# A change to a kernel

A Trainium2 kernel in raw Bass. Each change is traced through the code before it is run; then its result is given, and at the end why.

## The inputs

From the reference program:

~~~python
kernel_name = 'mk_seq_preln_d2_jaxref_r8_ba61b9'
~~~

The reference program's inputs, by name, type and shape:

~~~text
L0_attn_x: float32 [4, 1024, 128]
L0_attn_wq: float32 [128, 128]
L0_attn_bq: float32 [128]
L0_attn_wk: float32 [128, 128]
L0_attn_bk: float32 [128]
L0_attn_wv: float32 [128, 128]
L0_attn_bv: float32 [128]
L0_attn_wo: float32 [128, 128]
L0_attn_bo: float32 [128]
L0_ffn_Wqkv: float32 [6, 128, 3072]
L0_ffn_q_scale: float32 [6, 64]
L0_ffn_k_scale: float32 [6, 64]
L0_ffn_Wo: float32 [6, 1024, 128]
L0_ffn_ln_g: float32 [6, 128]
L0_ffn_ln_b: float32 [6, 128]
L0_ffn_W1: float32 [6, 128, 682]
L0_ffn_b1: float32 [6, 682]
L0_ffn_W2: float32 [6, 341, 128]
L0_ffn_b2: float32 [6, 128]
L1_attn_W_Q: float32 [128, 128]
L1_attn_W_K: float32 [128, 128]
L1_attn_W_V: float32 [128, 128]
L1_attn_W_O: float32 [128, 128]
L1_ffn_g1: float32 [128]
L1_ffn_g2: float32 [128]
L1_ffn_Wq: float32 [128, 128]
L1_ffn_Wkc: float32 [32, 128]
L1_ffn_Wvc: float32 [32, 128]
L1_ffn_Wo: float32 [128, 128]
L1_ffn_Wr: float32 [8, 128]
L1_ffn_expert_bias: float32 [8]
L1_ffn_sW1: float32 [128, 128]
L1_ffn_sW2: float32 [128, 128]
L1_ffn_sW3: float32 [128, 128]
L1_ffn_eW1: float32 [8, 128, 128]
L1_ffn_eW2: float32 [8, 128, 128]
L1_ffn_eW3: float32 [8, 128, 128]
~~~

## The kernel

This version passes the check below. Parts that the changes do not touch are left out, as marked.

~~~python
from contextlib import ExitStack
import numpy as np
import concourse.bass as bass
from concourse import mybir
F32 = mybir.dt.float32
F32R = mybir.dt.float32r
BF16 = mybir.dt.bfloat16
U32 = mybir.dt.uint32
ACT = mybir.ActivationFunctionType
ALU = mybir.AluOpType
AX = mybir.AxisListType
P = 128
D = 128
BATCH, SEQ = 4, 1024
TILES = SEQ // P
NT = BATCH * TILES
BANK = 512
CHUNKS = SEQ // BANK
TPB = BANK // P
HEADS_PER_UNIT = 4
ROWS = P // HEADS_PER_UNIT
MASKED = -1.0e30
DEPTH, LHEADS, LDIM, WINDOW = 6, 16, 64, 32
INNER = LHEADS * LDIM
FF = int(D * 4 * 2 / 3)
QK_SCALE = 8.0
WPT = P // WINDOW
HPC = BANK // LDIM
PAIRS = LHEADS // 2
TABLES = 2
FBLOCKS = [(k, min(P, FF - k)) for k in range(0, FF, P)]
DHEADS, DDIM = 4, 32
EXPERTS = 8
CONST_WIDTH = 3 * P + 4 * WINDOW + EXPERTS
class Engine:
    def __init__(self, queue, semaphore):
        self.queue, self.semaphore, self.count, self.passed = queue, semaphore, 0, {}
    def wait(self, *events):
        for event in events:
            if isinstance(event, list):
                self.wait(*event)
            elif event is not None and self.passed.get(event[0].name, 0) < event[1]:
                self.passed[event[0].name] = event[1]
                self.queue.wait_ge(event[0], event[1])
    def do(self, instruction, *events, signal=True):
        self.wait(*events)
        made = instruction(self.queue)
        if not signal:
            return None
        self.count += 1
        made.then_inc(self.semaphore, 1)
        return self.semaphore, self.count
    def dma(self, out, in_, channel, *events):
        self.wait(*events)
        channel.count += 16
        self.queue.dma_start(out, in_).then_inc(channel.semaphore, 16)
        return channel.semaphore, channel.count
    def last(self):
        return (self.semaphore, self.count) if self.count else None
class Channel:
    def __init__(self, semaphore):
        self.semaphore, self.count = semaphore, 0
class Ring:
    def __init__(self, views):
        self.views, self.free, self.at = views, [[] for _ in views], -1
    def take(self):
        self.at = (self.at + 1) % len(self.views)
        freed, self.free[self.at] = self.free[self.at], []
        return self.at, self.views[self.at], freed
    def release(self, slot, *events):
        self.free[slot] = list(events)
def weave(main, side, per=1):
    for _ in main:
        for _ in range(per):
            next(side, None)
    for _ in side:
        pass
def chain(*parts):
    for part in parts:
        yield from part
def bcast(ap, axis, n):
    shape = list(ap.shape)
    return ap.unsqueeze(axis).to_broadcast(shape[:axis] + [n] + shape[axis:])
def rotary_constants():
    f = np.float32
    t = np.arange(SEQ, dtype=f)
    theta = f(10000.0) ** (f(-2.0) * np.arange(4, dtype=f) / f(8))
    ang = t[:, None] * theta[None, :]
    cos_a, sin_a = np.repeat(np.cos(ang), 2, -1), np.repeat(np.sin(ang), 2, -1)
    theta = f(1.0) / f(10000.0) ** (np.arange(0, 8, 2, dtype=f) / f(8))
    ang = np.concatenate([t[:, None] * theta[None, :]] * 2, -1)
    cos_c, sin_c = np.cos(ang), np.sin(ang)
    sign = np.array([-1] * 4 + [1] * 4, f)
    small = np.concatenate([cos_a, sin_a * sign, cos_c, sin_c * sign], -1)
    half = np.arange(0, LDIM, 2, dtype=f)
    freqs = t[:, None] * (f(1.0) / f(10000.0) ** (half / f(LDIM)))[None, :]
    base = (half + f(0.4 * LDIM)) / f(1.4 * LDIM)
    power = (t - SEQ // 2) / f(WINDOW // 2)
    scale = base[None, :] ** power[:, None]
    cos, sin = np.cos(freqs), np.sin(freqs)
    local = np.concatenate([cos * scale * f(QK_SCALE), sin * scale * f(QK_SCALE),
                            cos / scale, sin / scale], -1)
    by_tile = lambda a: np.ascontiguousarray(
        a.astype(f).reshape(TILES, P, -1).transpose(1, 0, 2).reshape(P, -1))
    return by_tile(small), by_tile(local)
def mask_constants():
    i = np.arange(P)
    causal_qk = np.where(i[:, None] < i[None, :], MASKED, 0.0)
    q, k = np.arange(WINDOW)[:, None], np.arange(2 * WINDOW)[None, :] - WINDOW
    window = np.where((q < k) | (q > k + WINDOW), MASKED, 0.0)
    first = np.where(k < 0, MASKED, window)
    usual = np.tile(window, (WPT, 1))
    opening = np.concatenate([first] + [window] * (WPT - 1), 0)
    numbers = np.tile(np.arange(EXPERTS), (P, 1))
    return np.concatenate([np.eye(P), causal_qk, causal_qk.T, usual, opening, numbers], 1).astype(np.float32)
def build(nc, ins, out, stages="ABCD"):
    with ExitStack() as whole:
        enter = whole.enter_context
        pe = Engine(nc.tensor, enter(nc.semaphore("tensor_done")))
        act = Engine(nc.scalar, enter(nc.semaphore("scalar_done")))
        dve = Engine(nc.vector, enter(nc.semaphore("vector_done")))
        pool = Engine(nc.gpsimd, enter(nc.semaphore("gpsimd_done")))
        sp = Engine(nc.sync, enter(nc.semaphore("sync_done")))
        def channel(name):
            return Channel(enter(nc.semaphore(f"dma_{name}")))
        def sb(scope, name, shape, dt=F32):
            return scope.enter_context(nc.sbuf_tensor(name, [P] + list(shape), dt))
        def everyone_waits():
            events = [e.last() for e in (pe, act, dve, pool)]
            for e in (pe, act, dve, pool, sp):
                e.wait(*events)
        psum = enter(nc.psum_tensor("psum", [P, 8, BANK], F32))
# ... lines 133 to 165 left out
        def normalise(src, dst, ready, dst_free, rms=False):
# ... lines 167 to 172 left out
            if rms:
                got = dve.do(lambda e: e.tensor_tensor(sd[:, :, 0], mv[:, :, 0], mv[:, :, 0], ALU.mult), got)
                got = dve.do(lambda e: e.tensor_tensor(mv[:, :, 1], mv[:, :, 1], sd[:, :, 0], ALU.add), got)
            eps = eps_rms if rms else eps_ln
            root = act.do(lambda e: e.activation(sd[:, :, 0], mv[:, :, 1], ACT.Sqrt, bias=eps[:, 0:1]), got)
# ... lines 178 to 188 left out
        def transpose_tiles(src, dst, ring, ready, dst_free, evacuate=None, engine=act):
            done = []
            for c in range(CHUNKS):
                slot, bank, freed = ring.take()
                for t in range(TPB):
                    turned = pe.do(lambda e, t=t: e.transpose(
                        bank[:, P * t:P * (t + 1)], src[:, TPB * c + t, :], ident[:, :]),
                        ready, freed, signal=t == TPB - 1)
                move = evacuate or (lambda e, o, i: e.copy(o, i) if engine is act else e.tensor_copy(o, i))
                got = engine.do(lambda e: move(e, dst[:, BANK * c:BANK * (c + 1)], bank), turned, dst_free)
                ring.release(slot, got)
                done.append(got)
            return done
        def transposed_weight(scope, name, source, rows, ring, ch):
            raw = sb(scope, f"{name}_raw", [D])
            turned = sb(scope, name, [rows])
            loaded = sp.dma(raw[0:rows, :], source, ch)
            slot, bank, freed = ring.take()
            t = pe.do(lambda e: e.transpose(bank[:, 0:rows], raw[0:rows, :], ident[0:rows, 0:rows]), loaded, freed)
            got = dve.do(lambda e: e.tensor_copy(turned[:, :], bank[:, 0:rows]), t)
            ring.release(slot, got)
            return turned, got
        class FullAttention:
# ... lines 212 to 253 left out
            def split(self, engine, src, dst, order, ready, freed):
# ... lines 255 to 266 left out
                return end
            def turn(self, src, unit, dst, ready, dst_free, blocks):
                for n in range(blocks):
                    for c in range(CHUNKS):
                        slot, bank, freed = self.side.take()
                        for t in range(TPB):
                            lo = unit * HEADS_PER_UNIT if self.own_keys else n
                            hi = lo + (HEADS_PER_UNIT if self.own_keys else 1)
                            turned = pe.do(lambda e, t=t, lo=lo, hi=hi: e.transpose(
                                bank[:, P * t:P * (t + 1)],
                                src[:, TPB * c + t, lo:hi, :].rearrange("p h w -> p (h w)").bitcast(F32),
                                ident[:, :]), ready, freed, signal=t == TPB - 1)
                        yield n, c, slot, bank, turned
# ... lines 280 to 340 left out
            def unit_second(self, b, unit, state):
# ... lines 342 to 362 left out
                for kt_i in range(TILES):
                    for c in range(CHUNKS):
# ... lines 365 to 368 left out
                        for g in range(HEADS_PER_UNIT):
# ... lines 370 to 385 left out
                            yield
                        waiting.append(group)
                        if len(waiting) > 1:
                            values(waiting.pop(0))
                        yield
                done = values(waiting.pop(0))
                self.kt.release(kslot, got)
                self.q2.release(q2slot, got)
# ... lines 394 to 433 left out
            def first(i):
                if i >= len(order):
                    return
                b, u = order[i]
                if u == 0:
                    yield from prepare(b, states[b])
                yield from att.unit_first(b, u, states[b])
# ... lines 441 to 448 left out
        def mha_stage(name, w_names, biases, rot, causal):
            with ExitStack() as scope:
# ... lines 451 to 502 left out
                        a = dve.do(lambda e: e.tensor_tensor(t1, q, cos(0, 8), ALU.mult), end, free["turn"])
# ... lines 504 to 527 left out
                def conclude(b, state):
# ... lines 529 to 531 left out
                    for c in range(CHUNKS):
# ... lines 533 to 541 left out
                        yield
                    free["xnt2"] = got
                xnt2 = sb(scope, f"{name}_xnt2", [SEQ])
                pipeline(att, prepare, conclude)
                everyone_waits()
        def local_stage():
            kept = nc.dram_tensor("kept_x", (P, NT, D), F32, kind="Internal").ap()
            with ExitStack() as scope:
                def buf(name, shape, dt=F32):
                    return sb(scope, f"b_{name}", shape, dt)
                proj, turns = Ring(banks[0:2]), Ring(banks[2:4])
                score, out_ring, ff_ring = Ring(banks[4:6]), Ring(banks[6:7]), Ring(banks[7:8])
                ch_small = channel("b_small")
                gain, shift_ = buf("gain", [DEPTH]), buf("shift", [DEPTH])
                b1 = buf("b1", [2, len(FBLOCKS), DEPTH])
                b2 = buf("b2", [DEPTH, D])
                qk_scale = buf("qk_scale", [2, DEPTH, LDIM])
                base_table = buf("base_table", [TILES, 4, LDIM // 2])
                with nc.allow_non_contiguous_dma(reason="parameters by feature, a few thousand words"):
                    sp.dma(gain[:, :], ins["L0_ffn_ln_g"].rearrange("l d -> d l"), ch_small)
                    sp.dma(shift_[:, :], ins["L0_ffn_ln_b"].rearrange("l d -> d l"), ch_small)
                    for part in range(2):
                        for n, (lo, size) in enumerate(FBLOCKS):
                            sp.dma(b1[0:size, part, n, :],
                                   ins["L0_ffn_b1"][:, FF * part + lo:FF * part + lo + size].rearrange("l f -> f l"),
                                   ch_small)
                for n, name in enumerate(("L0_ffn_q_scale", "L0_ffn_k_scale")):
                    sp.dma(qk_scale[:, n, :, :].rearrange("p l d -> p (l d)"),
                           ins[name].rearrange("l d -> (l d)").partition_broadcast(P), ch_small)
# ... lines 571 to 576 left out
                w_qk = [buf(f"w_qk{n}", [2 * INNER]) for n in range(2)]
                w1, w2 = buf("w1", [2 * FF]), buf("w2", [len(FBLOCKS), D])
                w_v, w_o = buf("w_v", [INNER]), buf("w_o", [PAIRS, D])
                w_vt = w_v[:, :].rearrange("p (a b) -> p a b", a=PAIRS)
# ... lines 581 to 583 left out
                ch_vo = channel("b_vo")
                layer = [dict() for _ in range(DEPTH)]
                use = {"qk": [None, None], "ff": None, "vo": [None, None], "raw": None,
                       "table": [None] * TABLES}
                def load_layer(l):
                    n, s = l % 2, layer[l]
                    s["qk"] = sp.dma(w_qk[n][:, :], ins["L0_ffn_Wqkv"][l, :, 0:2 * INNER], ch_qk[n], use["qk"][n])
                    sp.dma(w_v[:, :], ins["L0_ffn_Wqkv"][l, :, 2 * INNER:], ch_vo, use["raw"])
                    s["vo_raw"] = sp.dma(w_o[:, :, :], ins["L0_ffn_Wo"][l].rearrange("(c p) d -> p c d", p=P), ch_vo)
                def load_feed_forward(l):
                    full = FF // P
                    sp.dma(w1[:, :], ins["L0_ffn_W1"][l], ch_ff, use["ff"])
                    sp.dma(w2[:, 0:full, :], ins["L0_ffn_W2"][l, 0:full * P, :].rearrange(
                        "(c p) d -> p c d", p=P), ch_ff)
                    layer[l]["ff"] = sp.dma(w2[0:FF - full * P, full, :], ins["L0_ffn_W2"][l, full * P:, :], ch_ff)
                def prepare_layer(l):
                    n, tn, s = l % 2, l % TABLES, layer[l]
                    for k in range(4):
                        for half in (slice(0, LDIM // 2), slice(LDIM // 2, LDIM)):
                            s["table"] = pool.do(lambda e: e.tensor_tensor(
                                table[tn][:, :, k, half], base_table[:, :, k, :],
                                bcast(qk_scale[:, k // 2, l, half], 1, TILES), ALU.mult), use["table"][tn])
                        yield
                    for c in range(PAIRS // 4):
                        slot, bank, freed = turns.take()
                        for p in range(4):
                            lo = (4 * c + p) * P
                            t = pe.do(lambda e: e.transpose(bank[:, P * p:P * (p + 1)], w_v[:, lo:lo + P], ident[:, :]),
                                      s["vo_raw"], freed, signal=p == 3)
                        turned = dve.do(lambda e: e.tensor_copy(
                            w_vt[:, 4 * c:4 * (c + 1), :].rearrange("p a b -> p (a b)"), bank), t)
                        turns.release(slot, turned)
                        yield
                    for odd in range(2):
                        rows = slice(LDIM * odd, LDIM * (odd + 1))
                        for c in range(PAIRS // 4):
                            slot, bank, freed = turns.take()
                            for p in range(4):
                                t = pe.do(lambda e: e.matmul(
                                    bank[:, D * p:D * (p + 1)], w_vt[rows, 4 * c + p, :], w_o[rows, 4 * c + p, :],
                                    start=True, stop=True), turned, freed, signal=p == 3)
                            got = dve.do(lambda e: e.tensor_copy(
                                w_vo[n][:, odd::2, 2 * c:2 * (c + 1), :].rearrange("p g m d -> p m g d"),
                                bank.rearrange("p (m g d) -> p m g d", m=2, g=2)), t, use["vo"][n])
                            turns.release(slot, got)
                            yield
                    use["raw"], s["vo"] = t, got
                flat = x[:, :, :].rearrange("p t d -> p (t d)")
                part = [flat[:, BANK * n:BANK * (n + 1)] for n in range(8)]
                rot = Ring(part[0:6])
                square = Ring(part[6:8])
                cross = Ring([buf(f"cross{n}", [BANK]) for n in range(2)])
                norm = Ring([buf(f"norm{n}", [3, 2 * LHEADS]) for n in range(2)])
                xs = Ring([buf(f"xs{n}", [TILES, D]) for n in range(2)])
                xst = Ring([buf(f"xst{n}", [SEQ]) for n in range(2)])
                xnt = Ring([buf("xnt", [SEQ])])
                q_t = Ring([buf(f"q_t{n}", [PAIRS, P]) for n in range(2)])
                k_t = buf("k_t", [PAIRS, 2, 3, P])
                v_w = buf("v_w", [3 * WPT, 4, D])
                k_ring, v_ring = Ring([0, 1, 2]), Ring([0, 1, 2])
                prob = Ring([buf(f"prob{n}", [2, HPC, WINDOW]) for n in range(3)])
                prob_t = Ring([buf(f"prob_t{n}", [4, P]) for n in range(3)])
                stat = Ring([buf(f"stat{n}", [3, HPC]) for n in range(3)])
                gate = Ring([buf(f"gate{n}", [BANK]) for n in range(1)])
                hidden = Ring([buf(f"hidden{n}", [len(FBLOCKS), BANK]) for n in range(1)])
                ch_xs = [channel(f"b_xs{n}") for n in range(2)]
                z = [pool.do(lambda e: e.memset(k_t[:, :, :, :, :], 0.0))]
                act.wait(z[0])
                dve.wait(z[0])
                ch_kept = channel("b_kept")
                y_ready = []
                for b in range(BATCH):
                    tiles = slice(TILES * b, TILES * (b + 1))
                    y_ready.append([normalise(x[:, tiles, :], y[:, tiles, :], x_loaded[b], None)])
                x_kept = sp.dma(kept, x[:, :, :], ch_kept, x_loaded)
                for e in (dve, act, pool, pe):
                    e.wait(x_kept, y_ready[-1])
                def shifted(b):
                    slot, buffer, freed = xs.take()
                    t0, half, ch = TILES * b, D // 2, ch_xs[slot]
                    rows = y[:, t0:t0 + TILES, :]
                    z = pool.do(lambda e: e.memset(buffer[0:1, 0, half:D], 0.0), freed)
                    sp.dma(buffer[:, :, 0:half], rows[:, :, 0:half], ch, y_ready[b], freed, z)
                    sp.dma(buffer[1:P, :, half:D], rows[0:P - 1, :, half:D], ch)
                    moved = sp.dma(buffer[0:1, 1:TILES, half:D], rows[P - 1:P, 0:TILES - 1, half:D], ch)
                    return slot, buffer, [moved, z]
                batches = {}
                def open_batch(l, b):
                    slot, buffer, loaded = shifted(b)
                    yield
                    yield
                    tslot, turned, freed = xst.take()
                    ready = transpose_tiles(buffer, turned, turns, loaded, freed, engine=dve)
                    xs.release(slot, ready)
                    batches[l, b] = {"xst": turned, "slot": tslot, "ready": ready}
                    yield
                tiles = {}
                def project(l, b, t):
                    s, info = batches[l, b], {"rot": []}
                    tiles[l, b, t] = info
                    nslot, nm, nfreed = norm.take()
                    tab = table[l % TABLES]
                    for c in range(4):
                        slot, bank, freed = proj.take()
                        got = pe.do(lambda e: e.matmul(bank, s["xst"][:, P * t:P * (t + 1)],
                                                       w_qk[l % 2][:, BANK * c:BANK * (c + 1)], start=True, stop=True),
                                    s["ready"], layer[l]["qk"], freed)
                        heads = bank.rearrange("p (h d) -> p h d", h=HPC)
                        sslot, sq, sfreed = square.take()
                        squared = act.do(lambda e: e.activation(sq, bank, ACT.Square), got, sfreed)
                        yield
                        rslot, r, rfreed = rot.take()
                        cslot, x2, cfreed = cross.take()
                        k = 2 * (c // 2)
                        rh, xh = (a.rearrange("p (h d) -> p h d", h=HPC) for a in (r, x2[:, :]))
                        straight = dve.do(lambda e: e.tensor_tensor(
                            rh, heads, bcast(tab[:, t, k, :], 1, HPC), ALU.mult), squared, rfreed, layer[l]["table"])
                        crossed = dve.do(lambda e: e.tensor_tensor(
                            xh, heads, bcast(tab[:, t, k + 1, :], 1, HPC), ALU.mult), cfreed)
                        proj.release(slot, crossed)
                        summed = dve.do(lambda e: e.tensor_reduce(
                            nm[:, 0, HPC * c:HPC * (c + 1)], sq.rearrange("p (h d) -> p h d", h=HPC), AX.X, ALU.add),
                            squared, nfreed)
                        square.release(sslot, summed)
                        half = LDIM // 2
                        for a, o, op in ((0, half, ALU.subtract), (half, 0, ALU.add)):
                            added = pool.do(lambda e: e.tensor_tensor(
                                rh[:, :, a:a + half], rh[:, :, a:a + half], xh[:, :, o:o + half], op), crossed)
                        cross.release(cslot, added)
                        info["rot"].append((rslot, r, added))
                        yield
                    use["qk"][l % 2] = got
                    use["table"][l % TABLES] = crossed
                    root = act.do(lambda e: e.activation(nm[:, 1, :], nm[:, 0, :], ACT.Sqrt), summed)
                    held = dve.do(lambda e: e.tensor_scalar(nm[:, 2, :], nm[:, 1, :], 1e-12, None, ALU.max), root)
                    inv = dve.do(lambda e: e.reciprocal(nm[:, 0, :], nm[:, 2, :]), held)
                    for c, (rslot, r, added) in enumerate(info["rot"]):
                        rh = r.rearrange("p (h d) -> p h d", h=HPC)
                        scaled = pool.do(lambda e: e.tensor_tensor(
# ... lines 723 to 725 left out
                    norm.release(nslot, scaled)
                def turn(l, b, t):
                    s, info = batches[l, b], tiles[l, b, t]
                    qslot, qt, qfreed = q_t.take()
                    kslot, _, kfreed = k_ring.take()
                    vslot, _, vfreed = v_ring.take()
                    for c in range(4):
# ... lines 733 to 754 left out
                        for g in range(4):
                            got = pe.do(lambda e: e.matmul(
                                bank[WINDOW * g:WINDOW * (g + 1), :],
                                s["xst"][:, P * t + WINDOW * w:P * t + WINDOW * (w + 1)],
                                w_vo[l % 2][:, g, :, :].rearrange("p m d -> p (m d)"), start=True, stop=True,
                                tile_position=(0, WINDOW * g)), layer[l]["vo"], freed, signal=g == 3)
                        v = v_w[:, WPT * vslot + w, :, :].rearrange("p m d -> p (m d)")
                        info["v"] = act.do(lambda e: e.copy(v, bank), got, vfreed)
                        proj.release(slot, info["v"])
                        yield
                    use["vo"][l % 2] = got
                    info.update(qslot=qslot, qt=qt, kslot=kslot, vslot=vslot)
                    if t == TILES - 1:
                        xst.release(s["slot"], got)
                def per_head(ap):
                    return bcast(bcast(ap, 1, 2), 3, WINDOW)
                def attend(l, b, t):
                    info = tiles[l, b, t]
                    before = tiles[l, b, t - 1] if t else None
                    mask = opening_mask if t == 0 else window_mask
                    ks, qt = info["kslot"], info["qt"]
                    info["prob"] = []
                    for c in range(2):
                        slot, bank, freed = score.take()
                        halves = bank.rearrange("p (s h k) -> p s h k", s=2, h=HPC)
                        pe.do(lambda e: e.matmul(
                            halves, ident_bf[:, :], bcast(mask.rearrange("p (s k) -> p s k", s=2), 2, HPC),
                            start=True, stop=False, skip_group_check=True),
                              freed, info["q"], info["k"], before and before["k"], signal=False)
                        by_head = bank.rearrange("p (s h k) -> p h s k", s=2, h=HPC)
                        for p in range(4):
                            for w in range(WPT):
                                q = qt[:, 4 * c + p, WINDOW * w:WINDOW * (w + 1)]
                                rows = slice(WINDOW * w, WINDOW * (w + 1))
                                k = k_t[:, 4 * c + p, :, :, :].rearrange("p h s q -> p h (s q)")
                                at = P * ks + WINDOW * (w - 1)
                                if w or (t and ks):
                                    spans = [(at, slice(0, 2))]
                                else:
                                    spans = [(at + WINDOW, slice(1, 2))]
                                    if t:
                                        spans.append((P * 3 - WINDOW, slice(0, 1)))
                                for lo, to in spans:
                                    n = WINDOW * (to.stop - to.start)
                                    got = pe.do(lambda e: e.matmul(
                                        by_head[rows, 2 * p:2 * p + 2, to, :], q, k[:, :, lo:lo + n].rearrange(
                                            "p h (s q) -> p h s q", q=WINDOW),
                                        start=False, stop=True, skip_group_check=True,
                                        tile_position=(0, WINDOW * w)), signal=p == 3 and w == WPT - 1)
                            if p == 1:
                                yield
                        sslot, st, sfreed = stat.take()
                        pslot, pr, pfreed = prob.take()
                        top = dve.do(lambda e: e.tensor_reduce(st[:, 0, :], by_head, AX.XY, ALU.max), got, sfreed)
                        less = dve.do(lambda e: e.tensor_tensor(
                            pr[:, :, :, :], halves, per_head(st[:, 0, :]), ALU.subtract), top, pfreed)
# ... lines 811 to 813 left out
                        total = dve.do(lambda e: e.tensor_reduce(
                            st[:, 1, :], pr[:, :, :, :].rearrange("p s h k -> p h s k"), AX.XY, ALU.add), power)
                        inv = dve.do(lambda e: e.reciprocal(st[:, 2, :], st[:, 1, :]), total)
                        done = pool.do(lambda e: e.tensor_tensor(
                            pr[:, :, :, :], pr[:, :, :, :], per_head(st[:, 2, :]), ALU.mult), inv)
                        stat.release(sslot, done)
                        info["prob"].append((pslot, pr, done))
                        yield
                    q_t.release(info["qslot"], got)
                    if before:
                        k_ring.release(before["kslot"], got)
                    if t == TILES - 1:
                        k_ring.release(ks, got)
                def combine(l, b, t):
                    info = tiles[l, b, t]
                    before = tiles[l, b, t - 1] if t else None
                    oslot, obank, ofreed = out_ring.take()
                    started = set()
                    for c in range(2):
                        pslot, pr, ready = info["prob"][c]
# ... lines 834 to 845 left out
                        for j in range(4):
                            m, half = 2 * c + j // 2, j % 2
                            for w in range(WPT):
                                if half == 0 and w == 0:
                                    if not t:
                                        continue
                                    at = WPT * before["vslot"] + WPT - 1
                                else:
                                    at = WPT * info["vslot"] + w - 1 + half
                                rows = slice(WINDOW * w, WINDOW * (w + 1))
                                done = pe.do(lambda e: e.matmul(
                                    obank[rows, 0:D], pt[:, j, rows], v_w[:, at, m, :], start=w not in started,
                                    stop=c == 1 and j == 3, skip_group_check=True, tile_position=(0, WINDOW * w)),
                                    got, info["v"], before and before["v"], ofreed, signal=j == 3 and w == WPT - 1)
                                started.add(w)
                        prob_t.release(tslot, done)
                        yield
                    rows = y[:, TILES * b + t, :]
                    end = dve.do(lambda e: e.tensor_tensor(rows, rows, obank[:, 0:D], ALU.add), done, y_ready[b])
                    out_ring.release(oslot, end)
                    info["y"] = end
                    if before:
                        v_ring.release(before["vslot"], done)
                    if t == TILES - 1:
                        v_ring.release(info["vslot"], done)
                        y_ready[b] = [end]
                def feed_forward(l, b):
                    s = layer[l]
                    slot, buffer, loaded = shifted(b)
                    yield
                    rows = y[:, TILES * b:TILES * (b + 1), :]
                    biased = pool.do(lambda e: e.tensor_tensor(rows, rows, bcast(b2[:, l, :], 1, TILES), ALU.add),
                                     loaded, y_ready[b])
                    yield
                    yield
                    normed = normalise(buffer, buffer, loaded, None)
                    yield
                    xslot, xn, xfreed = xnt.take()
                    ready = transpose_tiles(buffer, xn, ff_ring, normed, xfreed, evacuate=lambda e, o, i: e.activation(
                        o, i, ACT.Identity, bias=shift_[:, l:l + 1], scale=gain[:, l:l + 1]))
                    xs.release(slot, ready)
                    yield
                    for c in range(CHUNKS):
                        hslot, hid, hfreed = hidden.take()
                        for f, (lo, size) in enumerate(FBLOCKS):
                            for part in (1, 0):
                                bslot, bank, freed = ff_ring.take()
                                got = pe.do(lambda e: e.matmul(
                                    bank[0:size, :], w1[:, FF * part + lo:FF * part + lo + size],
                                    xn[:, BANK * c:BANK * (c + 1)], start=True, stop=True), ready, s["ff"], freed)
                                bias = b1[0:size, part, f, l:l + 1]
                                if part:
                                    gslot, gt, gfreed = gate.take()
                                    opened = act.do(lambda e: e.activation(gt[0:size, :], bank[0:size, :], ACT.Gelu,
                                                                           bias=bias), got, gfreed)
                                    ff_ring.release(bslot, opened)
                                else:
                                    made = dve.do(lambda e: e.scalar_tensor_tensor(
                                        out=hid[0:size, f, :], in0=bank[0:size, :], scalar=bias, in1=gt[0:size, :],
                                        op0=ALU.add, op1=ALU.mult), got, opened, hfreed)
                                    ff_ring.release(bslot, made)
                                    gate.release(gslot, made)
                                yield
                        bslot, bank, freed = ff_ring.take()
                        for t in range(TPB):
                            for f, (lo, size) in enumerate(FBLOCKS):
                                got = pe.do(lambda e: e.matmul(
                                    bank[:, P * t:P * (t + 1)], hid[0:size, f, P * t:P * (t + 1)], w2[0:size, f, :],
                                    start=f == 0, stop=f == len(FBLOCKS) - 1), made, freed,
                                    signal=t == TPB - 1 and f == len(FBLOCKS) - 1)
                            yield
                        hidden.release(hslot, got)
                        part = rows[:, TPB * c:TPB * (c + 1), :]
                        end = dve.do(lambda e: e.tensor_tensor(
                            part, part, bank.rearrange("p (t d) -> p t d", t=TPB), ALU.add), got, biased)
                        ff_ring.release(bslot, end)
                        yield
                    xnt.release(xslot, got)
                    use["ff"] = got
                    y_ready[b] = [end]
                stream = [(l, b, t) for l in range(DEPTH) for b in range(BATCH) for t in range(TILES)]
                load_layer(0)
                for _ in prepare_layer(0):
                    pass
                for _ in open_batch(0, 0):
                    pass
                background = []
                for i in range(len(stream) + 3 + TILES):
                    work = [stage(*stream[i - lag]) for lag, stage in enumerate((project, turn, attend, combine))
                            if 0 <= i - lag < len(stream)]
                    if i < len(stream):
                        l, b, t = stream[i]
                        if b == 0 and t == 3 and l + 1 < DEPTH:
                            load_layer(l + 1)
                        if b == 1 and t == 2:
                            load_feed_forward(l)
                        if b == 1 and t == 3 and l + 1 < DEPTH:
                            background.append(prepare_layer(l + 1))
                        if t == TILES - 2 and i + 2 < len(stream):
                            background.insert(0, open_batch(*stream[i + 2][0:2]))
                    if i >= 4 and i - 4 < len(stream) and stream[i - 4][2] == TILES - 1:
                        background.append(feed_forward(*stream[i - 4][0:2]))
                    turn_no = 0
                    while work:
                        work = [w for w in work if next(w, work) is not work]
                        turn_no += 1
                        if background and turn_no % 2 == 0 and next(background[0], work) is work:
                            background.pop(0)
                for rest in background:
                    for _ in rest:
                        pass
                everyone_waits()
                back = sp.dma(x[:, :, :], kept, ch_kept)
                for b in range(BATCH):
                    rows = slice(TILES * b, TILES * (b + 1))
                    x_loaded[b] = dve.do(lambda e: e.tensor_tensor(x[:, rows, :], x[:, rows, :], y[:, rows, :],
                                                                   ALU.add), back)
                everyone_waits()
        def moe_stage():
            with ExitStack() as scope:
                att = FullAttention(scope, "d", DDIM, False, float(1.0 / np.sqrt(np.float32(DDIM))), False)
                side, qkv_width = att.side, D + 2 * DDIM
                ch = channel("d_w")
                raw = sb(scope, "d_raw", [2, D])
                small_raw = sb(scope, "d_small_raw", [2 * D])
                w_qkv, w_out = sb(scope, "d_w_qkv", [qkv_width]), sb(scope, "d_w_out", [D])
                gains = sb(scope, "d_gains", [1])
                sp.dma(raw[:, 0, :], ins["L1_ffn_Wq"], ch)
                sp.dma(raw[:, 1, :], ins["L1_ffn_Wo"], ch)
                sp.dma(small_raw[0:DDIM, 0:D], ins["L1_ffn_Wkc"], ch)
                sp.dma(small_raw[0:DDIM, D:2 * D], ins["L1_ffn_Wvc"], ch)
                loaded = sp.dma(gains[:, :], ins["L1_ffn_g1"].rearrange("(d o) -> d o", o=1), ch)
                act.wait(loaded)
                slot, bank, freed = side.take()
                pe.do(lambda e: e.transpose(bank[:, 0:D], raw[:, 0, :], ident[:, :]), loaded, freed, signal=False)
                for n in range(2):
                    pe.do(lambda e: e.transpose(bank[:, D + DDIM * n:D + DDIM * (n + 1)],
                                                small_raw[0:DDIM, D * n:D * (n + 1)], ident[0:DDIM, 0:DDIM]),
                          signal=False)
                t = pe.do(lambda e: e.transpose(bank[:, qkv_width:qkv_width + D], raw[:, 1, :], ident[:, :]))
                dve.do(lambda e: e.tensor_copy(w_qkv[:, :], bank[:, 0:qkv_width]), t)
                w_ready = dve.do(lambda e: e.tensor_copy(w_out[:, :], bank[:, qkv_width:qkv_width + D]), t)
                side.release(slot, w_ready)
                yn = sb(scope, "d_yn", [TILES, D])
                ynt = sb(scope, "d_ynt", [SEQ])
                qkv = sb(scope, "d_qkv", [TILES, qkv_width])
                free = {}
                def prepare(b, state):
                    tiles = slice(TILES * b, TILES * (b + 1))
                    inner = normalise(x[:, tiles, :], y[:, tiles, :], x_loaded[b], None)
                    yield
                    normed = normalise(y[:, tiles, :], yn, inner, free.get("yn"), rms=True)
                    yield
                    parts = transpose_tiles(yn, ynt, side, normed, free.get("ynt"), evacuate=lambda e, o, i: e.activation(
                        o, i, ACT.Identity, scale=gains[:, 0:1]))
                    free["yn"] = parts[-1]
                    yield
                    for t in range(TILES):
                        slot, bank, freed = side.take()
                        got = pe.do(lambda e: e.matmul(bank[:, 0:qkv_width], ynt[:, P * t:P * (t + 1)], w_qkv[:, :],
                                                       start=True, stop=True), parts, w_ready, freed)
                        end = dve.do(lambda e: e.tensor_copy(qkv[:, t, :], bank[:, 0:qkv_width]), got, free.get("qkv"))
                        side.release(slot, end)
                        yield
                    free["ynt"] = got
                    heads = lambda lo, n: qkv[:, :, lo:lo + n * DDIM].rearrange(
                        "p t (h d) -> p t h d", d=DDIM)
# ... lines 1013 to 1021 left out
                    state["v_ready"] = dve.do(lambda e: e.tensor_copy(v[:, :, :, 0:DDIM], heads(D + DDIM, 1)),
                                              end, vfreed, att.cleared)
                    free["qkv"] = state["v_ready"]
                    yield
                def conclude(b, state):
                    for c in range(CHUNKS):
                        slot, bank, freed = side.take()
                        for t in range(TPB):
                            got = pe.do(lambda e: e.matmul(
                                bank[:, P * t:P * (t + 1)], att.ot[:, P * (TPB * c + t):P * (TPB * c + t + 1)],
                                w_out[:, :], start=True, stop=True), att.ot_ready, freed, signal=t == TPB - 1)
                        rows = y[:, TILES * b + TPB * c:TILES * b + TPB * (c + 1), :]
                        end = dve.do(lambda e: e.tensor_tensor(
                            rows, rows, bank.rearrange("p (t d) -> p t d", t=TPB), ALU.add), got)
                        side.release(slot, end)
                        yield
# ... lines 1038 to 1040 left out
            with ExitStack() as scope:
# ... lines 1042 to 1045 left out
                turned = [sb(scope, f"d_turned{k}", [n_w, D]) for k in range(3)]
                for k, (own, shared) in enumerate((("L1_ffn_eW1", "L1_ffn_sW1"), ("L1_ffn_eW3", "L1_ffn_sW3"),
                                                   ("L1_ffn_eW2", "L1_ffn_sW2"))):
                    sp.dma(raw[k][:, 0:EXPERTS, :], ins[own].rearrange("e a b -> a e b"), ch)
# ... lines 1050 to 1082 left out
                where = te("where", EXPERTS, U32)
                second, combine = te("second"), Ring([te(f"combine{n}") for n in range(2)])
                one = sb(scope, "d_one", [5, TILES])
                act.wait(loaded)
# ... lines 1087 to 1184 left out
def kernel(**inputs):
# ... lines 1186 to 1190 left out
    given.update(c_small=small, c_local=local, c_masks=mask_constants())
    arrays = {f"in_{name}": value for name, value in given.items()}
    ins = {name: nc.dram_tensor(f"in_{name}", value.shape, mybir.dt.from_np(value.dtype),
                                kind="ExternalInput").ap() for name, value in given.items()}
    out = nc.dram_tensor("out_x", (BATCH, SEQ, D), F32, kind="ExternalOutput").ap()
# ... lines 1196 to 1198 left out
~~~

## The check

Each version is built for the chip and then run in the instruction-level simulator with its race detector on. The run must end, and the outputs must be finite and agree with the reference within bounds. A version can fail by a data race, a semaphore race, a deadlock, NaN or inf, wrong values, a read of memory that it has not written, or a refusal by the build. The simulator fills memory that was never written with NaN and refuses most reads of bytes that still belong to an earlier tile.

## Change 1, to the kernel above

~~~diff
--- before.py
+++ after.py
@@ -932,7 +932,7 @@
                 background = []
                 for i in range(len(stream) + 3 + TILES):
                     work = [stage(*stream[i - lag]) for lag, stage in enumerate((project, turn, attend, combine))
-                            if 0 <= i - lag < len(stream)]
+                            if 0 <= i - lag < len(stream)][::-1]
                     if i < len(stream):
                         l, b, t = stream[i]
                         if b == 0 and t == 3 and l + 1 < DEPTH:
@@ -949,7 +949,7 @@
                     while work:
                         work = [w for w in work if next(w, work) is not work]
                         turn_no += 1
-                        if background and turn_no % 2 == 0 and next(background[0], work) is work:
+                        if background and turn_no % 3 == 0 and next(background[0], work) is work:
                             background.pop(0)
                 for rest in background:
                     for _ in rest:
~~~

### Trace

1. Hunk by hunk.
 - Hunk 1 appends `[::-1]` to the `work` list. Each round now steps combine, attend, turn, project. It touches the take/release order of `proj`, `rot`, `k_ring`, `v_ring`, `prob` and `q_t`.
 - Hunk 2 changes `turn_no % 2` to `turn_no % 3`. It changes how often `open_batch`, `feed_forward` and `prepare_layer` advance, and so when `use[...]`, `y_ready` and `layer[...]` are set relative to `load_layer` and `load_feed_forward`.

2. Hunk 1, names. Does a stage read a key not yet made? turn(i-1) reads `tiles` from project one round before, attend reads `info["q"]` from turn one round before, and combine reads `info["prob"]` likewise. `while work:` drains every stage before the next round, so the keys exist.

3. Hunk 1, `proj` (2 slots). project takes a slot, yields, then releases after `crossed`. The printed release in turn's loop comes before its yield; its take is left out. Over one project yield exactly one turn step falls in between, in either order. Assuming that turn yields twice per c, once before its `proj` take: A0=0, w0=1, A1=0, w1=1, A2=0, w2=1, A3=0, w3=1. No slot is taken while held.

4. Hunk 1, `v_ring` (3 slots). turn(i-1) takes the slot of tile i-4, which combine(i-3) still reads in the same round, at block `WPT - 1` only. The copy of w=3 waits on a matmul issued after combine's matmuls. The Trainium skill's TensorE page says matmuls complete in program order, so that wait covers them. Reversal only puts combine earlier. `k_ring`, `q_t` and `prob` have their previous holder released a round earlier or, for `prob` c=1, in combine's first step against attend's fifth. `k_ring` and `q_t` close on the printed lines; `prob` rests on the left-out part of combine.

5. Hunk 2, demand in `next` calls.
 - `open_batch`: 3 yields + end = 4.
 - `feed_forward`: FF=341 gives 3 blocks; 5 + 2·(6+4+1) = 27 yields, + end = 28.
 - `prepare_layer`: 4+2+4 = 10 yields, + end = 11.
 
 One batch (8 rounds) needs 32, plus 11 per layer.

6. Supply. project shows 8 yields, so a round has at least 9 turns; turn and the loop at lines 723 to 725 are partly left out. Nine turns gave 4 background steps before and give 3 now. Four per round is only 32 per batch, below demand, so the passing version must have had at least 10 turns. With 10 or 11 the new rate is 3, with 12 to 14 it is 4, and only 15 or more gives 5. One yield per pass in the left-out project loop would make 13.

7. What must be finished by when? `load_feed_forward(l)` runs at b=1, t=2 and overwrites the single `w1`, `w2` after waiting on `use["ff"]`. That is set only at the very end of a `feed_forward`, by `use["ff"] = got`. Layer l-1's batch 3 must therefore have been wholly issued by then. feed_forward(0,3) is appended at i=35; `load_feed_forward(1)` is called at i=42.

8. Rounds 35 to 41 are seven. At rate 6: 42 − 4 for `open_batch` = 38 ≥ 28. At rate 5: 31 ≥ 28, with the earlier backlog drained. At rate 4: 24, against 28 plus the 11 slots `prepare_layer(1)` left behind, so feed_forward(0,3) has about 13 of 28 steps done. At rate 3, feed_forward(0,2) itself is unfinished.

9. Consequence at i=42: the sync queue issues `sp.dma(w1[:, :], ins["L0_ffn_W1"][l], ch_ff, use["ff"])` with the `got` of an older `feed_forward`. The pending one later issues matmuls on `w1[...]` and `w2[...]` waiting only on `ready`, `s["ff"]` (layer 0's old load) and `freed`. None of these waits on the new DMA, and the DMA does not wait on those matmuls. The DMA write and the TensorE reads of the same SBUF bytes are unordered.

10. Other places. At rate 4, open_batch(4,0) also precedes the end of feed_forward(3,0): 44+28 = 72 steps against 76−8 = 68, so it copies a `y` without the last update. At rate 3, `prepare_layer(3)` has not started at i=96, and `layer[l]["table"]` would be missing while the kernel is being built. `open_batch` itself, inserted at the front, reaches its `batches[l, b]` line by its third step, in time at either rate.

11. Weighing. The reversal is harmless as far as printed. The slower background starves `feed_forward`, and the first fault met should be the `w1`/`w2` reload racing pending matmuls; wrong values would follow. A missing key during the build is the alternative if rounds have only 10 or 11 turns. A pass would need 15 or more turns per round. Forecast: a data race.

Verdict before the run: it fails with a data race (chance of passing: 7 in 100).

### Result

The version failed with a data race.

~~~text
RaceCondition: Single-core race (core 0)
READ(b_w1) without proper synchronization with prior op WRITE(b_w1) that updates dma_b_ff to 64, but this READ only waited on dma_b_ff >= 48. The prior op is SDMA packets on HWDGE queue of SP (qSPDynamicHW) engines 0,1,2,3,4,5,6,7,8,9,10,11,12,13,14,15 (#70 on engine 0).
Prior Instruction I-21216 :  SP DMACopy wait:S[tensor_done]>=4005 out=[dt.float32@b_w1_set:[[682, 128], [1, 682]]] in=[dt.float32@in_L0_ffn_W1_set+87296:[[682, 128], [1, 682]]] queue=qSPDynamicHW mode=Copy oob_is_err=True cce_op=AluOpType.bypass single_packet=False ant_dge_precooked=True  update:S[dma_b_ff]+=16
Current Instruction I-20816 :  PE Matmult out=[dt.float32@psum_set+3584:[[4096, 128], [1, 512]]] in=[dt.float32@b_xnt_set:[[1024, 128], [1, 512]], dt.float32@b_w1_set+341:[[682, 128], [1, 128]]] start_tensor_calc=True stop_tensor_calc=True tile_size=(128, 128) tile_position=(0, 0)  update:S[tensor_done]++1
~~~

## Trying a fix

Steps 7 to 9 found it: `dma_b_ff` at 64 is layer 1's `w1` load, 48 is layer 0's three loads, and `tensor_done` 4005 is the stale `use["ff"]`. Finishing the background once per batch before `open_batch` also cures step 10's places and keeps both changed lines.

~~~diff
--- before.py
+++ after.py
@@ -943,5 +943,8 @@
                             background.append(prepare_layer(l + 1))
                         if t == TILES - 2 and i + 2 < len(stream):
-                            background.insert(0, open_batch(*stream[i + 2][0:2]))
+                            for rest in background:
+                                for _ in rest:
+                                    pass
+                            background = [open_batch(*stream[i + 2][0:2])]
                     if i >= 4 and i - 4 < len(stream) and stream[i - 4][2] == TILES - 1:
                         background.append(feed_forward(*stream[i - 4][0:2]))
~~~

At t=6 every queued `feed_forward` and `prepare_layer` is fully issued, so `use["ff"]`, `y_ready` and `layer[l]["table"]` are current before the next load, `open_batch` or layer. `open_batch` then has two rounds for its three needed steps, enough at three per round. The drain falls between rounds, where no printed stage holds a `proj` slot. The remaining risk is the reversed order in the left-out lines of turn and combine; a pass is likely. Chance of passing: 87 in 100.

The patched version passed the check.

The pass bears out the cause, though it was not run on a chip. The patch cures the fault and keeps both changed lines. It gives up part of the slow pacing: steps left at t=6 are issued in one block. The forecast's "At t=6 every queued" is too wide: `i + 2 < len(stream)` skips the stream's last batch, which the closing loop drains. The drain also covers step 10's places; no run tested the reversal alone.

## Why change 1 failed

A buffer's reload is safe only if it is ordered after the buffer's last reader. Here only the reload's wait event can give that order, and the event is recorded at a generator's end, so the generator has to be fully issued before the reload is. Neither the reload's wait nor the matmul's wait orders this pair otherwise.

`% 2` protected the passing kernel: 12 to 14 turns a round, likely but resting on left-out lines, give at least 6 steps, and 38 cover the 28.

A chip would be harmed (not run): layer 0 matmuls can read layer 1 weights. The Trainium skill's architecture overview says that the engines run in parallel and synchronise only through semaphores, and no wait on one covers this pair.

The trace in hindsight. The forecast was right, and steps 7 to 9 decided it. Step 9 slips in one detail: the `w2` matmuls wait on `made` and `freed`, not on `ready` and `s["ff"]`, which leaves its conclusion standing.

Step 6 left the turn count open because of unseen lines. The result narrows it: by the trace's count, rate 3 would stop the build at i=96 for a missing `table`, and rate 5 finishes in time, so rate 4 with 12 to 14 turns is likely. The reported matmul belongs to the sixth step of a `feed_forward`, so at that rate it was likely already queued when the load was issued; its lower instruction number, 20816 against 21216, fits that. Step 9 names only the matmuls that are issued later, and the same order is missing for both.

Steps 3 and 4 rest partly on left-out lines. The fault that step 10 adds at rate 4 was not reached by the failing run; in the patched version the drain issues each `feed_forward` of a layer before the next layer's `open_batch` of that batch.

To carry over. When a change alters the pace of background generators, count their steps up to each reload of a buffer whose wait event a generator records after its last read; until the generator has recorded it, that event names an earlier use.
